# A change to a kernel

A Trainium2 kernel in raw Bass. Each change is traced through the code before it is run; then its result is given, and at the end why.

## The inputs

From the reference program:

~~~python
kernel_name = 'mk_decoder_postln_d1_seqx_r8_0f0d08'
~~~

The reference program's inputs, by name, type and shape:

~~~text
x: float32 [4, 256, 256]
ctx_1024: float32 [4, 256, 128]
L0_attn_Wr: float32 [256, 256]
L0_attn_Wk: float32 [256, 256]
L0_attn_Wv: float32 [256, 256]
L0_attn_Wg: float32 [256, 256]
L0_attn_Wo: float32 [256, 256]
L0_attn_time_decay: float32 [16, 16]
L0_attn_time_first: float32 [16, 16]
L0_attn_tm_k: float32 [256]
L0_attn_tm_v: float32 [256]
L0_attn_tm_r: float32 [256]
L0_attn_tm_g: float32 [256]
L0_attn_ln_w: float32 [256]
L0_attn_ln_b: float32 [256]
L0_xattn_Wq: float32 [128, 128]
L0_xattn_bq: float32 [128]
L0_xattn_Wk: float32 [128, 128]
L0_xattn_bk: float32 [128]
L0_ffn_gate_W_packed: int32 [2048, 128]
L0_ffn_gate_scales: float32 [2048, 8]
L0_ffn_up_W_packed: int32 [2048, 128]
L0_ffn_up_scales: float32 [2048, 8]
L0_ffn_down_W_packed: int32 [256, 1024]
L0_ffn_down_scales: float32 [256, 64]
~~~

## The kernel

This version passes the check below. Parts that the changes do not touch are left out, as marked.

~~~python
from contextlib import ExitStack
import concourse.bass as bass
from concourse import mybir
ALU = mybir.AluOpType
ACT = mybir.ActivationFunctionType
F32 = mybir.dt.float32
F16 = mybir.dt.float16
BF16 = mybir.dt.bfloat16
I32 = mybir.dt.int32
U32 = mybir.dt.uint32
U16 = mybir.dt.uint16
AX = mybir.AxisListType
RMAX = bass.bass_isa.ReduceOp.max
P = 128
B, T, C = 4, 256, 256
N = B * T
D = 16
HPH = P // D
GROUPS = 2
TB = N // GROUPS
GT = TB // P
TILES = N // P
MLP = 2048
NT = MLP // P
PC = 512
EPS = 1e-5
X_UP = 2048.0
W_UP = 4096.0
I_DOWN = 2.0 ** -8
CODE_UP = 2.0 ** 14
V, K, R, G = range(4)
SLOT = {K: 0, R: 1, G: 2, V: 3}
UNITS = [(V, 0, 0), (K, 0, 0), (R, 0, 0), (V, 0, 1), (K, 0, 1), (R, 0, 1), (G, 0, 0), (G, 0, 1)]
UNITS += [(m, 1, h) for m in (V, K, R, G) for h in range(2)]
MIXES = [(m, g) for g in range(GROUPS) for m in (V, K, R, G)]
PASSES = [(g, h) for g in range(GROUPS) for h in range(2)]
SCANS = [(q, j) for q in range(len(PASSES)) for j in range(D)]
SPREADS = [(q, j) for q in range(len(PASSES)) for j in [None] + list(range(D))]
PIECES = [(w, e, f) for w in range(3) for e in range(2) for f in range(2048 // PC)]
UPPIECES = 2 * len(PIECES) // 3
def make_plan():
    plan = [("xx", 0), ("mix", 0), ("mix", 1), ("mix", 2), ("proj", 0), ("parts", 0), ("proj", 1), ("proj", 2),
            ("diag", 0), ("spread", 0), ("spread", 1), ("use", 0), ("spread", 2), ("use", 1)]
    beside = {s: [] for s in range(len(SCANS))}
    beside[0] += [("proj", 3), ("xx", 1), ("mix", 3)]
    beside[1] += [("proj", 4), ("parts", 1), ("mix", 4)]
    beside[2] += [("proj", 5), ("mix", 5)]
    beside[3] += [("proj", 6), ("mix", 6)]
    beside[4] += [("proj", 7)]
    beside[5] += [("mix", 7)]
    for u in range(8, 16):
        beside[u - 2] += [("proj", u)]
    beside[6] += [("codes", 0)]
    beside[7] += [("parts", 2), ("codes", 1)]
    beside[8] += [("parts", 3), ("codes", 2), ("G",)]
    beside[9] += [("scale", 0)]
    beside[11] += [("scale", 1)]
    for d in range(UPPIECES):
        beside[11 + d] += [("piece", d)]
        beside[13 + d] += [("low", d)]
    for i in range(4):
        beside[15 + i] += [("qk", i)]
        beside[20 + i] += [("energy", i)]
        beside[22 + i] += [("exp", i)]
        beside[28 + i] += [("attT", i)]
    beside[26] += [("rowsum",)]
    beside[27] += [("norm",)]
    beside[36] += [("y", 0)]
    beside[39] += [("aff0", 0)]
    beside[40] += [("stat0", 0)]
    beside[42] += [("rows0", 0)]
    beside[44] += [("aff", 0)]
    beside[49] += [("stat1", 0)]
    beside[51] += [("rows1", 0)]
    beside[53] += [("x1T", 0)]
    beside[55] += [("xm", 0)]
    beside[59] += [("stat2", 0)]
    beside[61] += [("rows2", 0)]
    beside[63] += [("x2T", 0), ("x2lo", 0)]
    for s, (q, j) in enumerate(SCANS):
        here = SPREADS.index((q, j))
        upto = SPREADS.index(SCANS[s + 1]) if s + 1 < len(SCANS) else here
        for i in range(here + 1, upto + 1):
            if i + 1 < len(SPREADS):
                plan.append(("spread", i + 1))
            plan.append(("use", i))
        plan += [("scan", s)]
        if s:
            plan.append(("sum", s - 1))
        if j == 2 and q:
            plan.append(("fin", q - 1))
        if j == 8 and q + 1 < len(PASSES):
            plan.append(("diag", q + 1))
        plan += beside[s]
    plan += [("sum", len(SCANS) - 1), ("fin", len(PASSES) - 1)]
    after = {0: [("y", 1), ("aff0", 1)], 1: [("scale", 2), ("stat0", 1)], 2: [("rows0", 1), ("aff", 1)], 5: [("stat1", 1)],
             6: [("rows1", 1)], 7: [("x1T", 1), ("xm", 1)], 9: [("stat2", 1)], 10: [("rows2", 1)], 11: [("x2T", 1), ("x2lo", 1)]}
    down_pieces = list(range(UPPIECES, len(PIECES)))
    for n in range(NT):
        plan.append(("ffn", 0, n))
        if n >= 3 and n - 3 < len(down_pieces):
            plan.append(("piece", down_pieces[n - 3]))
        if 4 <= n < 4 + len(down_pieces):
            plan.append(("low", down_pieces[n - 4]))
        plan += after.get(n, [])
    plan += [("ffn", 1, 0), ("ffn", 1, 1)]
    plan += [("down", 0), ("ffn", 1, 2), ("out", 0)]
    plan += [("ffn", 1, n) for n in range(3, NT)] + [("down", 1), ("out", 1)]
    return plan
PLAN = make_plan()
JOBS = [item for item in PLAN if item[0] in ("proj", "qk", "energy", "attT")]
def decoder_layer(nc, x_chan, x_tok, ctx_chan, w_chan, chan_vecs, ln_vecs, xq_chan, xq_bias,
                  packed, scale_rows_in, scale_rows_out, scale_flat, consts, out):
    with ExitStack() as stack:
        def sb(name, shape, dt=F32):
            return stack.enter_context(nc.sbuf_tensor(name, shape, dt))
        def sem(name):
            return stack.enter_context(nc.semaphore(name))
        region_a = sb("region_a", [P, 8192])
        xT = region_a[:, 0:2048].rearrange("p (h t) -> p h t", h=2)
        xx = region_a[:, 2048:4096].rearrange("p (h t) -> p h t", h=2)
        mix = region_a[:, 4096:8192].rearrange("p (m h t) -> p m h t", m=4, h=2)
# ... lines 123 to 126 left out
        proj = region_b[:, :].rearrange("p (m h t) -> p m h t", m=4, h=2)
        og = proj[:, SLOT[V]]
        inter = [r[:, :].bitcast(F16).rearrange("p (m n t) -> p m n t", m=2, n=NT) for r in (region_b, region_a)]
        region_c = sb("region_c", [P, 8192])
        kv = region_c[:, 0:1024].rearrange("p (s t) -> p s t", s=2)
        state = region_c[:, 1024:3072].rearrange("p (s t) -> p s t", s=4)
        prod = region_c[:, 3072:5120].rearrange("p (s t) -> p s t", s=4)
        flat = region_c[:, 4608:4992].rearrange("p (w n) -> p w n", w=3)
        vparts = region_c[:, 5120:8192].bitcast(BF16).rearrange("p (u m t) -> p u m t", u=4, m=3)
        ztmp = region_c[:, 5120:7168].rearrange("p (n c) -> p n c", n=TILES)
        x1T = region_c[:, 7168:8192].rearrange("p (k t) -> p k t", k=2)
# ... lines 138 to 142 left out
        packed_in = w16[:, 0].rearrange("p e m n -> p (e m n)").bitcast(I32).rearrange("p (w n) -> p w n", w=2)
        packed_down = w16[:, 1, 1].rearrange("p m n -> p (m n)").bitcast(I32)
        early = w16[:, 2].rearrange("p e m n -> p (e m n)").bitcast(F32)
        ctxT = early[:, 0:1024]
        queryT = early[:, 1024:2048]
        keyT = early[:, 2048:3072]
        wqk = early[:, 3072:3328].rearrange("p (m n) -> p m n", m=2)
        diag = early[:, 3328:3840]
        p16 = sb("p16", [P, 3, 2048], U16)
        scales = sb("scales", [P, 3, 2048])
# ... lines 153 to 156 left out
        attT = sb("attT", [P, 2, TILES, P])
        vstack = [sb("vstack0", [96, 4, N], BF16),
                  region_a[0:96, 2048:4096].bitcast(BF16).rearrange("p (q t) -> p q t", q=4)]
        const = sb("const", [P, 636])
        ident = const[:, 0:128]
        head_sum = const[:, 128:256]
        head_pick = const[:, 256:504]
        head_spread = const[:, 504:632]
        lane = const[:, 632:636]
        spread_w = sb("spread_w", [96, 4, P], BF16)
        keep = sb("keep", [P, TB])
        rest = keep
# ... lines 169 to 173 left out
        gm = sb("gm", [P, 8, 3])
# ... lines 175 to 180 left out
        psA = [stack.enter_context(nc.psum_tensor(f"psA{i}", [P, 1024], F32)) for i in range(2)]
        psB = stack.enter_context(nc.psum_tensor("psB", [P, 4, TB], F32))
        job_ps = [psA[0][:, 0:TB], psA[0][:, TB:1024]]
        spread_ps = [psB[:, 0, :], psB[:, 1, :]]
# ... lines 185 to 190 left out
        loaded = {n: sem("loaded_" + n) for n in loads}
# ... lines 192 to 201 left out
        S = {n: sem(n) for n in names}
        def vp_weight(m):
            return ("wv", "wk", "wr", "wg")[m]
        def unit_no(m, g, h):
            return UNITS.index((m, g, h))
        def used_jobs(u):
            return JOBS.index(("proj", u)) + 1
        def og_cols(q):
            g, h = PASSES[q]
            return og[:, h, TB * g:TB * g + TB]
        def unit(m, q):
            g, h = PASSES[q]
            return proj[:, SLOT[m], h, TB * g:TB * g + TB]
        def tiles_of(g):
            return list(range(GT * g, GT * g + GT))
        def ps_tile(g, n):
            return psA[g][:, (n % GT) * C:(n % GT) * C + C]
        def down_tile(g, n):
            return ps_tile(g, n) if g == 0 else psA[n % GT // 2][:, n % 2 * TB:n % 2 * TB + C]
        def out_chunks(g):
            return [tiles_of(g)] if g == 0 else [[n] for n in tiles_of(g)]
        NORMS = []
        for item in PLAN:
# ... lines 225 to 228 left out
        def norm_no(i, g, tiles=None):
            return NORMS.index((i, g, tiles or tiles_of(g)))
        def normals_before(i, g, tiles=None):
            return sum(len(t) for _, _, t in ACT_NORMS[:ACT_NORMS.index((i, g, tiles or tiles_of(g))) + 1])
        ACT_NORMS = []
        for item in PLAN:
# ... lines 235 to 238 left out
        def normals(stage, tiles):
            return normals_before(3, stage[1], tiles)
        block = stack.enter_context(nc.Block())
        @block.sync
        def _(sp):
            def load(dst, src, name):
                sp.dma_start(dst, src).then_inc(loaded[name], 16)
            def load_x(g):
                load(xT[:, :, TB * g:TB * g + TB], x_chan.rearrange("(h p) t -> p h t", p=P)[:, :, TB * g:TB * g + TB],
                     f"x{g}")
            def load_w(m):
                load(wproj[:, m], w_chan[m].rearrange("(k p) n -> p k n", p=P), vp_weight(m))
            def stack_v(u):
                g, h = PASSES[u]
                sp.wait_ge(S["rest2_ready"], u + 1)
                if u == 1:
                    sp.wait_ge(S["mix_ready"], len(MIXES))
                for quad in range(4):
                    for m in range(3):
                        sp.dma_start(vstack[h][32 * m:32 * m + 32, quad, TB * g:TB * g + TB],
                                     vparts[32 * quad:32 * quad + 32, u, m, :]).then_inc(stacked[u][quad], 16)
            load_x(0)
            load(cvec[:, :, :], chan_vecs.rearrange("(h p) v -> p h v", p=P), "cvec")
            load_w(V)
            load_w(K)
            load(const[:, :], consts, "const")
            load_w(R)
            load_x(1)
            stack_v(0)
            load_w(G)
            load(packed_in, packed[0:2].rearrange("w p n -> p w n"), "packed_in")
            load(packed_down, packed[2], "packed_down")
            load(flat, scale_flat.rearrange("w (p n) -> p w n", p=P), "flat")
            stack_v(1)
            for w in range(2):
                for k in range(8):
                    load(scales[16 * k:16 * k + 16, w, :], scale_rows_in[w, k:k + 1, :].broadcast_to([16, 2048]),
                         "scales_in")
            stack_v(2)
            stack_v(3)
            load(ctxT, ctx_chan, "ctx")
            load(wqk, xq_chan.rearrange("m p n -> p m n"), "wqk")
            load(qkb[:, :], xq_bias, "qkb")
            load(wo[:, :, :], w_chan[4].rearrange("(k p) n -> p k n", p=P), "wo")
            load(ln[:, :, :], ln_vecs.partition_broadcast(P), "ln")
            sp.wait_ge(S["job_done"], used_jobs(len(UNITS) - 1))
            load(xtok, x_tok.rearrange("(n p) c -> p n c", p=P), "xtok")
            sp.wait_ge(S["job_used"], len(JOBS))
            for k in range(8):
                load(scales[16 * k:16 * k + 16, 2, :].rearrange("p (c n) -> p c n", c=8),
                     scale_rows_out[:, k, :].partition_broadcast(16), "scales_out")
            stores = 0
            for g in range(GROUPS):
                for tiles in out_chunks(g):
                    stores += 1
                    sp.wait_ge(S["normal_ready"], normals(("out", g), tiles))
                    sp.dma_start(out[P * tiles[0]:P * tiles[-1] + P].rearrange("(n p) c -> p n c", p=P),
                                 ztmp[:, tiles[0]:tiles[-1] + 1, :]).then_inc(S["stored"], 16)
            sp.wait_ge(S["stored"], 16 * stores)
        @block.scalar
        def _(act):
            steps = [0]
            def step(ins):
                steps[0] += 1
                ins.then_inc(act_steps, 1)
            def sqrt(i, g, tiles):
                act.wait_ge(S["var_ready"], norm_no(i, g, tiles) + 1)
                a, b = tiles[0], tiles[-1] + 1
                act.activation(rstd[:, i, a:b], mv[:, i, a:b, 1], ACT.Sqrt, bias=eps[:, 0:1]).then_inc(S["sqrt_done"], 1)
            def normalize(i, g, tiles, dst, src):
                act.wait_ge(S["rows_ready"], norm_no(i, g, tiles) + 1)
                for n in tiles:
                    act.activation(dst(n), src(n), ACT.Identity, bias=shift[:, i, n:n + 1], scale=rstd[:, i, n:n + 1])\
                       .then_inc(S["normal_ready"], 1)
            act.wait_ge(loaded["cvec"], 16)
            step(act.activation(decay[:, :, 0], cvec[:, :, 4], ACT.Exp))
            act.wait_ge(act_steps, steps[0])
# ... lines 316 to 318 left out
            for h in range(2):
                act.activation(decay_ps[:, TB * h:TB * h + TB], keep[:, :], ACT.Copy, scale=decay[:, h, 1:2])\
                   .then_inc(S["decay_set"], 1)
            for item in PLAN:
                kind = item[0]
                if kind in ("proj", "qk", "attT"):
                    job = JOBS.index(item)
                    act.wait_ge(S["job_done"], job + 1)
                    ps = job_ps[job % 2]
                if kind == "proj":
                    m, g, h = UNITS[item[1]]
                    act.activation(proj[:, SLOT[m], h, TB * g:TB * g + TB], ps, ACT.Sigmoid if m == G else ACT.Copy)\
                       .then_inc(S["job_used"], 1)
                elif kind == "parts":
                    u = item[1]
                    g, h = PASSES[u]
                    act.wait_ge(S["job_used"], used_jobs(unit_no(V, g, h)))
                    act.activation(vparts[:, u, 0, :], unit(V, u), ACT.Copy).then_inc(S["high_ready"], 1)
                    act.wait_ge(S["rest1_ready"], u + 1)
                    act.activation(vparts[:, u, 1, :], rest[:, :], ACT.Copy).then_inc(S["mid_ready"], 1)
                elif kind == "codes":
                    w = item[1]
                    act.wait_ge(loaded["packed_down" if w == 2 else "packed_in"], 16)
                    src = packed_down if w == 2 else packed_in[:, w, :]
                    act.activation(p16[:, w, :], src.bitcast(U16)[:, 0:4096:2], ACT.Copy).then_inc(S["codes_ready"], 1)
                elif kind == "scale":
                    w = item[1]
                    act.wait_ge(S["g_ready"], 1)
                    act.wait_ge(loaded["scales_out" if w == 2 else "scales_in"], 16 * (8 if w == 2 else 16))
                    act.activation(scales[:, w, :], scales[:, w, :], ACT.Copy, scale=gm[:, 3, w:w + 1])\
                       .then_inc(S["scale_ready"], 1)
# ... lines 350 to 357 left out
                elif kind == "qk":
                    m, g = item[1] // 2, item[1] % 2
                    act.wait_ge(loaded["qkb"], 16)
                    act.activation((queryT, keyT)[m][:, TB * g:TB * g + TB], ps, ACT.Identity, bias=qkb[:, m:m + 1])\
                       .then_inc(S["job_used"], 1)
                elif kind == "exp":
                    i = item[1]
# ... lines 365 to 403 left out
                elif kind == "ffn":
# ... lines 405 to 408 left out
                        act.wait_ge(S["inter_ready"], s - 1)
                    act.activation(gelu[:, s % 2, :], gate_ps[s % 2], ACT.Gelu_apprx_tanh, scale=gm[:, 4, 0:1])\
                       .then_inc(S["gelu_done"], 1)
                    act.wait_ge(S["inter_ready"], s + 1)
                    act.activation(inter[g][:, 0, n, :], inter32[:, s % 2, :], ACT.Copy).then_inc(S["ihi_ready"], 1)
                elif kind == "out":
                    g = item[1]
                    for tiles in out_chunks(g):
# ... lines 417 to 419 left out
        def _(pool):
            steps = [0]
            def step(ins):
                steps[0] += 1
                ins.then_inc(pool_steps, 1)
            for item in PLAN:
                kind = item[0]
                if kind == "parts":
                    u = item[1]
                    if u == 0:
                        pool.wait_ge(S["decay_set"], 2)
                    if u:
                        pool.wait_ge(S["rest2_ready"], u)
                    pool.wait_ge(S["high_ready"], u + 1)
                    pool.tensor_tensor(rest[:, :], unit(V, u), vparts[:, u, 0, :], ALU.subtract).then_inc(S["rest1_ready"], 1)
                    pool.wait_ge(S["rest1_ready"], u + 1)
                    pool.wait_ge(S["mid_ready"], u + 1)
                    pool.tensor_tensor(vparts[:, u, 2, :], rest[:, :], vparts[:, u, 1, :], ALU.subtract)\
                        .then_inc(S["rest2_ready"], 1)
                elif kind == "G":
                    pool.wait_ge(S["absmax"], 1)
                    pool.partition_all_reduce(gm[:, 1, :], gm[:, 0, :], P, RMAX).then_inc(S["allmax"], 1)
                elif kind == "scan":
                    s = item[1]
                    q, j = SCANS[s]
                    pool.wait_ge(S["state_ready"], s + 1)
                    if s >= 4:
                        pool.wait_ge(S["sum_done"], s - 3)
                    if s == 3:
                        pool.wait_ge(S["absmax"], 1)
                    pool.tensor_tensor(prod[:, s % 4, :], state[:, s % 4, :], unit(R, q), ALU.mult)\
                        .then_inc(S["prod_ready"], 1)
                elif kind == "fin":
                    q = item[1]
                    pool.wait_ge(S["half_read"], q + 1)
                    pool.wait_ge(S["job_used"], used_jobs(unit_no(G, *PASSES[q])))
                    pool.tensor_tensor(og_cols(q), og_cols(q), unit(G, q), ALU.mult).then_inc(S["og_ready"], 1)
                elif kind == "piece":
                    d = item[1]
                    w, e, f = PIECES[d]
                    pool.wait_ge(S["scale_ready"], w + 1)
                    pool.wait_ge(S["bits_ready"], d + 1)
                    if d >= 2:
                        pool.wait_ge(S["lo_ready"], d - 1)
                    pool.tensor_tensor(full[:, d % 2, :], bits[:, 1 + d % 2, :].bitcast(F16),
                                       scales[:, w, PC * f:PC * f + PC], ALU.mult).then_inc(S["full_ready"], 1)
                elif kind == "aff0":
                    g = item[1]
                    pool.wait_ge(loaded["xtok"], 16)
                    pool.wait_ge(loaded["ln"], 16)
                    xg = xtok[:, GT * g:GT * g + GT, :]
                    pool.tensor_tensor(xg, xg, ln[:, 1:2, :].broadcast_to([P, GT, C]), ALU.add).then_inc(S["xlb_ready"], 1)
                elif kind == "aff":
                    g = item[1]
                    zg = ztmp[:, GT * g:GT * g + GT, :]
                    pool.wait_ge(S["normal_ready"], normals_before(0, g))
                    step(pool.tensor_tensor(zg, zg, ln[:, 0:1, :].broadcast_to([P, GT, C]), ALU.mult))
                    pool.wait_ge(pool_steps, steps[0])
                    pool.wait_ge(S["xlb_ready"], g + 1)
                    pool.tensor_tensor(zg, zg, xtok[:, GT * g:GT * g + GT, :], ALU.add).then_inc(S["z_ready"], 1)
        @block.tensor
        def _(pe):
            for item in PLAN:
                kind = item[0]
                if kind in ("proj", "qk", "energy", "attT"):
                    job = JOBS.index(item)
                    ps = job_ps[job % 2]
                    if job >= 2:
                        pe.wait_ge(S["job_used"], job - 1)
                if kind == "proj":
                    m, g, h = UNITS[item[1]]
                    i = MIXES.index((m, g))
                    pe.wait_ge(loaded[vp_weight(m)], 16)
                    pe.wait_ge(S["mix_ready"], i + 1)
                    for k in range(2):
                        mm = pe.matmul(ps, wproj[:, m, k, P * h:P * h + P], mix[:, i % 4, k, :], start=(k == 0), stop=(k == 1))
                    mm.then_inc(S["job_done"], 1)
                elif kind == "qk":
                    m, g = item[1] // 2, item[1] % 2
                    pe.wait_ge(loaded["ctx"], 16)
                    pe.wait_ge(loaded["wqk"], 16)
                    pe.matmul(ps, wqk[:, m, :], ctxT[:, TB * g:TB * g + TB], start=True, stop=True).then_inc(S["job_done"], 1)
                elif kind == "energy":
                    i = item[1]
                    pe.wait_ge(S["job_used"], JOBS.index(("qk", 3)) + 1)
                    for n in (2 * i, 2 * i + 1):
                        mm = pe.matmul(ps[:, (n % 2) * T:(n % 2) * T + T], queryT[:, P * n:P * n + P],
                                       keyT[:, T * (n // 2):T * (n // 2) + T], start=True, stop=True)
                    mm.then_inc(S["job_done"], 1)
                elif kind == "attT":
                    i = item[1]
                    pe.wait_ge(S["att_ready"], 2 * i + 2)
                    for n in range(2):
                        for k in range(2):
                            mm = pe.transpose(ps[:, (2 * n + k) * P:(2 * n + k + 1) * P], att[:, 2 * i + n, P * k:P * k + P],
                                              ident)
                    mm.then_inc(S["job_done"], 1)
                elif kind == "spread":
                    i = item[1]
# ... lines 519 to 522 left out
                    if j is None:
                        pe.wait_ge(loaded["const"], 16)
                        pe.wait_ge(S["diag_ready"], q + 1)
                        mm = pe.matmul(spread_ps[i % 2], head_sum, diag, start=True, stop=True)
                    else:
                        if j % 4 == 0:
                            pe.wait_ge(stacked[q][j // 4], 48)
                        if j == 0:
                            pe.wait_ge(S["spread_w_ready"], 4)
                        mm = pe.matmul(spread_ps[i % 2], spread_w[:, j % 4, :], vstack[h][:, j // 4, TB * g:TB * g + TB],
                                       start=True, stop=True)
                    mm.then_inc(S["spread_done"], 1)
                elif kind == "sum":
                    s = item[1]
# ... lines 537 to 542 left out
                elif kind == "y":
                    g = item[1]
                    pe.wait_ge(loaded["wo"], 16)
                    pe.wait_ge(S["og_ready"], 2 * g + 2)
                    if g == 0:
                        pe.wait_ge(S["job_used"], len(JOBS))
                    for n in tiles_of(g):
                        for k in range(2):
                            mm = pe.matmul(ps_tile(g, n), og[:, k, P * n:P * n + P], wo[:, k, :], start=(k == 0), stop=(k == 1))
                    mm.then_inc(S["y_done"], 1)
                elif kind == "x1T":
                    g = item[1]
                    pe.wait_ge(S["normal_ready"], normals_before(1, g))
                    for k in range(2):
                        for n in tiles_of(g):
                            at = k * TB + (n % GT) * P
                            mm = pe.transpose(psA[g][:, at:at + P], x1[:, n, P * k:P * k + P], ident)
                    mm.then_inc(S["x1T_done"], 1)
                elif kind == "xm":
                    g = item[1]
# ... lines 563 to 610 left out
        def _(dve):
            steps = [0]
            def step(ins):
                steps[0] += 1
                ins.then_inc(vec, 1)
            def own():
                dve.wait_ge(vec, steps[0])
            def stats(i, g, tiles, src):
                for n in tiles:
                    step(dve.bn_stats(lnst[:, n % 2, :], src(n)))
                    own()
                    ins = dve.bn_aggr(mv[:, i, n, :], lnst[:, n % 2, :])
                    if n != tiles[-1]:
                        step(ins)
                ins.then_inc(S["var_ready"], 1)
            def rows(i, g, tiles):
                a, b = tiles[0], tiles[-1] + 1
                dve.wait_ge(S["sqrt_done"], norm_no(i, g, tiles) + 1)
                step(dve.reciprocal(rstd[:, i, a:b], rstd[:, i, a:b]))
                own()
                dve.wait_ge(S["var_ready"], norm_no(i, g, tiles) + 1)
                dve.scalar_tensor_tensor(out=shift[:, i, a:b], in0=mv[:, i, a:b, 0], scalar=-1.0, in1=rstd[:, i, a:b],
                                         op0=ALU.mult, op1=ALU.mult).then_inc(S["rows_ready"], 1)
            kvb = [kv[:, s, :].rearrange("p (b t) -> p b t", t=T) for s in range(2)]
            step(dve.memset(keep[:, :], 1.0))
            own()
            step(dve.memset(keep[:, 0:TB:T], 0.0))
            step(dve.memset(eps[:, :], EPS))
            for s in range(2):
                step(dve.memset(kvb[s][:, :, 0:1], 0.0))
            for item in PLAN:
                kind = item[0]
                if kind == "xx":
                    g = item[1]
                    dve.wait_ge(loaded[f"x{g}"], 16)
                    xb = xT[:, :, TB * g:TB * g + TB].rearrange("p h (b t) -> p h b t", t=T)
                    xxb = xx[:, :, TB * g:TB * g + TB].rearrange("p h (b t) -> p h b t", t=T)
# ... lines 648 to 650 left out
                elif kind == "mix":
# ... lines 652 to 654 left out
                    if i == 0:
                        dve.wait_ge(loaded["cvec"], 16)
                    if i >= 4:
                        dve.wait_ge(S["job_done"], used_jobs(unit_no(m, 0, 1)))
                    for h in range(2):
                        ins = dve.scalar_tensor_tensor(out=mix[:, i % 4, h, :], in0=xx[:, h, TB * g:TB * g + TB],
                                                       scalar=cvec[:, h, m:m + 1], in1=xT[:, h, TB * g:TB * g + TB],
                                                       op0=ALU.mult, op1=ALU.add)
                    ins.then_inc(S["mix_ready"], 1)
                    if i == 2:
                        dve.wait_ge(loaded["const"], 16)
                        for j in range(4):
                            dve.tensor_scalar(spread_w[:, j, :], head_spread[0:96, :], lane[0:96, j:j + 1], None, ALU.mult)\
                               .then_inc(S["spread_w_ready"], 1)
                elif kind == "diag":
                    q = item[1]
                    g, h = PASSES[q]
                    dve.wait_ge(S["job_used"], used_jobs(unit_no(R, g, h)))
                    if q:
                        dve.wait_ge(S["spread_done"], SPREADS.index((q - 1, None)) + 1)
                    dve.scalar_tensor_tensor(out=diag, in0=unit(K, q), scalar=cvec[:, h, 5:6], in1=unit(R, q),
                                             op0=ALU.mult, op1=ALU.mult).then_inc(S["diag_ready"], 1)
                elif kind == "use":
                    i = item[1]
                    q, j = SPREADS[i]
                    dve.wait_ge(S["spread_done"], i + 1)
                    if j is None:
                        if q:
                            dve.wait_ge(S["rest2_ready"], q + 1)
                        dve.tensor_tensor(og_cols(q), spread_ps[i % 2], unit(V, q), ALU.mult).then_inc(S["spread_used"], 1)
                    else:
                        s = SCANS.index((q, j))
                        if s >= 2:
                            dve.wait_ge(S["state_ready"], s - 1)
                        vb = spread_ps[i % 2].rearrange("p (b t) -> p b t", t=T)
                        kb = unit(K, q).rearrange("p (b t) -> p b t", t=T)
                        dve.tensor_tensor(kvb[s % 2][:, :, 1:T], vb[:, :, 0:T - 1], kb[:, :, 0:T - 1], ALU.mult)\
                           .then_inc(S["spread_used"], 1)
                elif kind == "scan":
                    s = item[1]
                    q, j = SCANS[s]
                    h = PASSES[q][1]
                    dve.wait_ge(S["spread_used"], SPREADS.index((q, j)) + 1)
                    if s == 0:
                        dve.wait_ge(S["decay_set"], 2)
                        own()
                    if s >= 4:
                        dve.wait_ge(S["prod_ready"], s - 3)
                    dve.tensor_tensor_scan(state[:, s % 4, :], decay_ps[:, TB * h:TB * h + TB], kv[:, s % 2, :], 0.0,
                                           ALU.mult, ALU.add).then_inc(S["state_ready"], 1)
                    if s == 1:
                        dve.wait_ge(loaded["flat"], 16)
                        dve.tensor_reduce(gm[:, 0, :], flat, AX.X, ALU.max, apply_absolute_value=True)\
                           .then_inc(S["absmax"], 1)
                elif kind == "fin":
                    q = item[1]
                    dve.wait_ge(S["sum_done"], D * (q + 1))
                    dve.wait_ge(S["spread_used"], SPREADS.index((q, None)) + 1)
                    dve.tensor_tensor(og_cols(q), sum_ps[q % 2], og_cols(q), ALU.add).then_inc(S["half_read"], 1)
                elif kind == "G":
# ... lines 715 to 721 left out
                    own()
                    dve.tensor_scalar(gm[:, 3, :], gm[:, 5, :], W_UP * CODE_UP, None, ALU.mult).then_inc(S["g_ready"], 1)
                    step(dve.tensor_scalar(gm[:, 4, 0:1], gm[:, 2, 0:1], 1.0 / (X_UP * W_UP), None, ALU.mult))
                    step(dve.tensor_scalar(gm[:, 4, 1:2], gm[:, 5, 0:1], I_DOWN / (X_UP * W_UP), None, ALU.mult))
# ... lines 726 to 729 left out
                elif kind == "piece":
# ... lines 731 to 733 left out
                    if d == 0:
                        dve.wait_ge(S["mix_ready"], len(MIXES))
                    else:
                        dve.wait_ge(S["bits_ready"], d)
# ... lines 738 to 786 left out
                elif kind == "ffn":
# ... lines 788 to 792 left out
                        dve.wait_ge(S["ilo_ready"], s - 1)
                    dve.scalar_tensor_tensor(out=inter32[:, s % 2, :], in0=up_ps[s % 2], scalar=gm[:, 4, 1:2],
                                             in1=gelu[:, s % 2, :], op0=ALU.mult, op1=ALU.mult).then_inc(S["inter_ready"], 1)
                    if s == 0:
                        dve.wait_ge(S["og_ready"], len(PASSES))
                    if s == NT // 2:
                        dve.wait_ge(S["y_done"], 2)
# ... lines 800 to 817 left out
def kernel(**inputs):
# ... lines 819 to 823 left out
    def hidden_order(w):
        return w.reshape(w.shape[0], 8, P, 2).transpose(0, 1, 3, 2).reshape(w.shape[0], MLP)
    def dim_major(w):
        return w.reshape(2, HPH, D, -1).transpose(0, 2, 1, 3).reshape(c, -1)
    x = a["x"].reshape(n, c)
    gate, up, down = (a[f"L0_ffn_{m}_W_packed"] for m in ("gate", "up", "down"))
    sg, su, sd = (a[f"L0_ffn_{m}_scales"] for m in ("gate", "up", "down"))
    lanes = np.arange(P)
    to_sum = (lanes[:, None] // D == lanes[None, :] % HPH).astype(np.float32)
    pick = np.zeros((P, 248), np.float32)
    pick[lanes, 120 + lanes // D] = 1.0
    consts = np.concatenate([np.eye(P, dtype=np.float32), to_sum, pick, to_sum.T,
                             (lanes[:, None] // HPH % 4 == np.arange(4)[None, :]).astype(np.float32)], axis=1)
    data = {
        "x_chan": x.T,
        "x_tok": x,
# ... lines 840 to 856 left out
    for name, value in data.items():
        value = np.ascontiguousarray(value)
        arrays[name] = value
        args.append(nc.dram_tensor(name, value.shape, mybir.dt.from_np(value.dtype), kind="ExternalInput").ap())
    args.append(nc.dram_tensor("out", (n, c), F32, kind="ExternalOutput").ap())
# ... lines 862 to 865 left out
~~~

## The check

Each version is built for the chip and then run in the instruction-level simulator with its race detector on. The run must end, and the outputs must be finite and agree with the reference within bounds. A version can fail by a data race, a semaphore race, a deadlock, NaN or inf, wrong values, a read of memory that it has not written, or a refusal by the build. The simulator fills memory that was never written with NaN and refuses most reads of bytes that still belong to an earlier tile.

## Change 1, to the kernel above

~~~diff
--- before.py
+++ after.py
@@ -35,79 +35,66 @@
 MIXES = [(m, g) for g in range(GROUPS) for m in (V, K, R, G)]
 PASSES = [(g, h) for g in range(GROUPS) for h in range(2)]
 SCANS = [(q, j) for q in range(len(PASSES)) for j in range(D)]
-SPREADS = [(q, j) for q in range(len(PASSES)) for j in [None] + list(range(D))]
+FIRST = 4
+SPREADS = [(0, j) for j in (*range(6), None, *range(6, D))]
+SPREADS += [(q, j) for q in range(1, len(PASSES)) for j in (None, *range(D))]
 PIECES = [(w, e, f) for w in range(3) for e in range(2) for f in range(2048 // PC)]
 UPPIECES = 2 * len(PIECES) // 3
+BESIDE = {
+    ("proj", 3): 0, ("xx", 1): 0, ("mix", 3): 1, ("high", 0): -1, ("mid", 0): 0, ("diag", 0): 2,
+    ("proj", 4): 1, ("high", 1): 2, ("mid", 1): 3, ("mix", 4): 2, ("proj", 5): 3, ("mix", 5): 3,
+    ("proj", 6): 4, ("mix", 6): 5, ("proj", 7): 6, ("mix", 7): 7, ("flat",): 4, ("G",): 8,
+    ("codes", 0): 6, ("codes", 1): 7, ("codes", 2): 9, ("scale", 0): 10, ("scale", 1): 12,
+    ("high", 2): 11, ("mid", 2): 12, ("high", 3): 13, ("mid", 3): 14, ("scale", 2): 66,
+    ("rowsum",): 38, ("norm",): 39,
+    ("y", 0): 36, ("aff0", 0): 36, ("stat0", 0): 38, ("rows0", 0): 40, ("aff", 0): 41, ("stat1", 0): 44, ("rows1", 0): 46,
+    ("x1T", 0): 48, ("xm", 0): 50, ("stat2", 0): 53, ("rows2", 0): 55, ("x2T", 0): 57, ("x2lo", 0): 58,
+    ("y", 1): 65, ("aff0", 1): 60, ("stat0", 1): 66, ("rows0", 1): 67, ("aff", 1): 68, ("stat1", 1): 69, ("rows1", 1): 70,
+    ("x1T", 1): 71, ("xm", 1): 72, ("stat2", 1): 74, ("rows2", 1): 75, ("x2T", 1): 76, ("x2lo", 1): 77,
+    ("down", 0): 81, ("out", 0): 82, ("down", 1): 96, ("out", 1): 96,
+}
+for u in range(8, 16):
+    BESIDE[("proj", u)] = u
+for d in range(len(PIECES)):
+    BESIDE[("piece", d)] = 11 + d if d < UPPIECES else 67 + d - UPPIECES
+    BESIDE[("low", d)] = BESIDE[("piece", d)] + 2
+for i in range(4):
+    BESIDE[("qk", i)] = 17 + i
+    BESIDE[("energy", i)] = 22 + 2 * i
+    BESIDE[("exp", i)] = 24 + 2 * i
+    BESIDE[("attT", i)] = 32 + i
+BESIDE[("rowsum",)] = 31
+BESIDE[("norm",)] = 31
+LAG = {("pool", "high"): 1, ("pool", "mid"): 1, ("pool", "piece"): 1, ("act", "piece"): 1, ("vector", "energy"): 1,
+       ("tensor", "sum"): 1, ("act", "proj"): 0.5, ("act", "split"): 1, ("vector", "split"): 1}
 def make_plan():
-    plan = [("xx", 0), ("mix", 0), ("mix", 1), ("mix", 2), ("proj", 0), ("parts", 0), ("proj", 1), ("proj", 2),
-            ("diag", 0), ("spread", 0), ("spread", 1), ("use", 0), ("spread", 2), ("use", 1)]
-    beside = {s: [] for s in range(len(SCANS))}
-    beside[0] += [("proj", 3), ("xx", 1), ("mix", 3)]
-    beside[1] += [("proj", 4), ("parts", 1), ("mix", 4)]
-    beside[2] += [("proj", 5), ("mix", 5)]
-    beside[3] += [("proj", 6), ("mix", 6)]
-    beside[4] += [("proj", 7)]
-    beside[5] += [("mix", 7)]
-    for u in range(8, 16):
-        beside[u - 2] += [("proj", u)]
-    beside[6] += [("codes", 0)]
-    beside[7] += [("parts", 2), ("codes", 1)]
-    beside[8] += [("parts", 3), ("codes", 2), ("G",)]
-    beside[9] += [("scale", 0)]
-    beside[11] += [("scale", 1)]
-    for d in range(UPPIECES):
-        beside[11 + d] += [("piece", d)]
-        beside[13 + d] += [("low", d)]
-    for i in range(4):
-        beside[15 + i] += [("qk", i)]
-        beside[20 + i] += [("energy", i)]
-        beside[22 + i] += [("exp", i)]
-        beside[28 + i] += [("attT", i)]
-    beside[26] += [("rowsum",)]
-    beside[27] += [("norm",)]
-    beside[36] += [("y", 0)]
-    beside[39] += [("aff0", 0)]
-    beside[40] += [("stat0", 0)]
-    beside[42] += [("rows0", 0)]
-    beside[44] += [("aff", 0)]
-    beside[49] += [("stat1", 0)]
-    beside[51] += [("rows1", 0)]
-    beside[53] += [("x1T", 0)]
-    beside[55] += [("xm", 0)]
-    beside[59] += [("stat2", 0)]
-    beside[61] += [("rows2", 0)]
-    beside[63] += [("x2T", 0), ("x2lo", 0)]
+    plan = [(-2, item) for item in (("xx", 0), ("mix", 0), ("mix", 1), ("mix", 2), ("proj", 0), ("proj", 1), ("proj", 2),
+                                    ("spread", 0), ("spread", 1), ("use", 0), ("spread", 2), ("use", 1))]
     for s, (q, j) in enumerate(SCANS):
         here = SPREADS.index((q, j))
         upto = SPREADS.index(SCANS[s + 1]) if s + 1 < len(SCANS) else here
         for i in range(here + 1, upto + 1):
-            if i + 1 < len(SPREADS):
-                plan.append(("spread", i + 1))
-            plan.append(("use", i))
-        plan += [("scan", s)]
-        if s:
-            plan.append(("sum", s - 1))
-        if j == 2 and q:
-            plan.append(("fin", q - 1))
+            if i + 1 < len(SPREADS) and i > 1:
+                plan.append((s, ("spread", i + 1)))
+            if i > 1:
+                plan.append((s, ("use", i)))
+        plan += [(s, ("scan", s)), (s + 1, ("sum", s))]
+        if j == 3 and q:
+            plan.append((s, ("fin", q - 1)))
         if j == 8 and q + 1 < len(PASSES):
-            plan.append(("diag", q + 1))
-        plan += beside[s]
-    plan += [("sum", len(SCANS) - 1), ("fin", len(PASSES) - 1)]
-    after = {0: [("y", 1), ("aff0", 1)], 1: [("scale", 2), ("stat0", 1)], 2: [("rows0", 1), ("aff", 1)], 5: [("stat1", 1)],
-             6: [("rows1", 1)], 7: [("x1T", 1), ("xm", 1)], 9: [("stat2", 1)], 10: [("rows2", 1)], 11: [("x2T", 1), ("x2lo", 1)]}
-    down_pieces = list(range(UPPIECES, len(PIECES)))
-    for n in range(NT):
-        plan.append(("ffn", 0, n))
-        if n >= 3 and n - 3 < len(down_pieces):
-            plan.append(("piece", down_pieces[n - 3]))
-        if 4 <= n < 4 + len(down_pieces):
-            plan.append(("low", down_pieces[n - 4]))
-        plan += after.get(n, [])
-    plan += [("ffn", 1, 0), ("ffn", 1, 1)]
-    plan += [("down", 0), ("ffn", 1, 2), ("out", 0)]
-    plan += [("ffn", 1, n) for n in range(3, NT)] + [("down", 1), ("out", 1)]
-    return plan
-PLAN = make_plan()
+            plan.append((s, ("diag", q + 1)))
+    plan.append((len(SCANS) - 1, ("fin", len(PASSES) - 1)))
+    for g in range(GROUPS):
+        for n in range(NT):
+            t = len(SCANS) + NT * g + n
+            plan += [(t, ("ffn", g, n)), (t, ("split", g, n))]
+    plan += [(t + 0.5, item) for item, t in BESIDE.items()]
+    return sorted(plan, key=lambda entry: entry[0])
+TIMED_PLAN = make_plan()
+PLAN = [item for _, item in TIMED_PLAN]
+def plan_of(engine):
+    timed = [(t + LAG.get((engine, item[0]), 0), item) for t, item in TIMED_PLAN]
+    return [item for _, item in sorted(timed, key=lambda entry: entry[0])]
 JOBS = [item for item in PLAN if item[0] in ("proj", "qk", "energy", "attT")]
 def decoder_layer(nc, x_chan, x_tok, ctx_chan, w_chan, chan_vecs, ln_vecs, xq_chan, xq_bias,
                   packed, scale_rows_in, scale_rows_out, scale_flat, consts, out):
@@ -131,7 +118,7 @@
         kv = region_c[:, 0:1024].rearrange("p (s t) -> p s t", s=2)
         state = region_c[:, 1024:3072].rearrange("p (s t) -> p s t", s=4)
         prod = region_c[:, 3072:5120].rearrange("p (s t) -> p s t", s=4)
-        flat = region_c[:, 4608:4992].rearrange("p (w n) -> p w n", w=3)
+        flat = region_c[:, 7424:7808].rearrange("p (w n) -> p w n", w=3)
         vparts = region_c[:, 5120:8192].bitcast(BF16).rearrange("p (u m t) -> p u m t", u=4, m=3)
         ztmp = region_c[:, 5120:7168].rearrange("p (n c) -> p n c", n=TILES)
         x1T = region_c[:, 7168:8192].rearrange("p (k t) -> p k t", k=2)
@@ -146,6 +133,7 @@
         ctxT = early[:, 0:1024]
         queryT = early[:, 1024:2048]
         keyT = early[:, 2048:3072]
+        first_w = queryT[:, 0:FIRST * P].rearrange("p (j n) -> p j n", j=FIRST)
         wqk = early[:, 3072:3328].rearrange("p (m n) -> p m n", m=2)
         diag = early[:, 3328:3840]
         p16 = sb("p16", [P, 3, 2048], U16)
@@ -157,12 +145,12 @@
         attT = sb("attT", [P, 2, TILES, P])
         vstack = [sb("vstack0", [96, 4, N], BF16),
                   region_a[0:96, 2048:4096].bitcast(BF16).rearrange("p (q t) -> p q t", q=4)]
-        const = sb("const", [P, 636])
+        const = sb("const", [P, 640])
         ident = const[:, 0:128]
         head_sum = const[:, 128:256]
         head_pick = const[:, 256:504]
         head_spread = const[:, 504:632]
-        lane = const[:, 632:636]
+        lane = const[:, 632:640]
         spread_w = sb("spread_w", [96, 4, P], BF16)
         keep = sb("keep", [P, TB])
         rest = keep
@@ -266,14 +254,15 @@
             load_x(1)
             stack_v(0)
             load_w(G)
-            load(packed_in, packed[0:2].rearrange("w p n -> p w n"), "packed_in")
-            load(packed_down, packed[2], "packed_down")
             load(flat, scale_flat.rearrange("w (p n) -> p w n", p=P), "flat")
+            for w in range(2):
+                load(packed_in[:, w, :], packed[w], "packed_in")
             stack_v(1)
             for w in range(2):
                 for k in range(8):
                     load(scales[16 * k:16 * k + 16, w, :], scale_rows_in[w, k:k + 1, :].broadcast_to([16, 2048]),
                          "scales_in")
+            load(packed_down, packed[2], "packed_down")
             stack_v(2)
             stack_v(3)
             load(ctxT, ctx_chan, "ctx")
@@ -319,7 +308,7 @@
             for h in range(2):
                 act.activation(decay_ps[:, TB * h:TB * h + TB], keep[:, :], ACT.Copy, scale=decay[:, h, 1:2])\
                    .then_inc(S["decay_set"], 1)
-            for item in PLAN:
+            for item in plan_of("act"):
                 kind = item[0]
                 if kind in ("proj", "qk", "attT"):
                     job = JOBS.index(item)
@@ -329,16 +318,20 @@
                     m, g, h = UNITS[item[1]]
                     act.activation(proj[:, SLOT[m], h, TB * g:TB * g + TB], ps, ACT.Sigmoid if m == G else ACT.Copy)\
                        .then_inc(S["job_used"], 1)
-                elif kind == "parts":
+                elif kind == "high":
                     u = item[1]
                     g, h = PASSES[u]
+                    if u == 3:
+                        act.wait_ge(S["absmax"], 1)
                     act.wait_ge(S["job_used"], used_jobs(unit_no(V, g, h)))
                     act.activation(vparts[:, u, 0, :], unit(V, u), ACT.Copy).then_inc(S["high_ready"], 1)
+                elif kind == "mid":
+                    u = item[1]
                     act.wait_ge(S["rest1_ready"], u + 1)
                     act.activation(vparts[:, u, 1, :], rest[:, :], ACT.Copy).then_inc(S["mid_ready"], 1)
                 elif kind == "codes":
                     w = item[1]
-                    act.wait_ge(loaded["packed_down" if w == 2 else "packed_in"], 16)
+                    act.wait_ge(loaded["packed_down" if w == 2 else "packed_in"], 16 if w == 2 else 32)
                     src = packed_down if w == 2 else packed_in[:, w, :]
                     act.activation(p16[:, w, :], src.bitcast(U16)[:, 0:4096:2], ACT.Copy).then_inc(S["codes_ready"], 1)
                 elif kind == "scale":
@@ -409,7 +402,12 @@
                         act.wait_ge(S["inter_ready"], s - 1)
                     act.activation(gelu[:, s % 2, :], gate_ps[s % 2], ACT.Gelu_apprx_tanh, scale=gm[:, 4, 0:1])\
                        .then_inc(S["gelu_done"], 1)
+                elif kind == "split":
+                    g, n = item[1:]
+                    s = NT * g + n
                     act.wait_ge(S["inter_ready"], s + 1)
+                    if s == 0:
+                        act.wait_ge(S["og_ready"], len(PASSES))
                     act.activation(inter[g][:, 0, n, :], inter32[:, s % 2, :], ACT.Copy).then_inc(S["ihi_ready"], 1)
                 elif kind == "out":
                     g = item[1]
@@ -422,9 +420,9 @@
             def step(ins):
                 steps[0] += 1
                 ins.then_inc(pool_steps, 1)
-            for item in PLAN:
+            for item in plan_of("pool"):
                 kind = item[0]
-                if kind == "parts":
+                if kind == "high":
                     u = item[1]
                     if u == 0:
                         pool.wait_ge(S["decay_set"], 2)
@@ -432,6 +430,8 @@
                         pool.wait_ge(S["rest2_ready"], u)
                     pool.wait_ge(S["high_ready"], u + 1)
                     pool.tensor_tensor(rest[:, :], unit(V, u), vparts[:, u, 0, :], ALU.subtract).then_inc(S["rest1_ready"], 1)
+                elif kind == "mid":
+                    u = item[1]
                     pool.wait_ge(S["rest1_ready"], u + 1)
                     pool.wait_ge(S["mid_ready"], u + 1)
                     pool.tensor_tensor(vparts[:, u, 2, :], rest[:, :], vparts[:, u, 1, :], ALU.subtract)\
@@ -445,8 +445,8 @@
                     pool.wait_ge(S["state_ready"], s + 1)
                     if s >= 4:
                         pool.wait_ge(S["sum_done"], s - 3)
-                    if s == 3:
-                        pool.wait_ge(S["absmax"], 1)
+                    if j == 0:
+                        pool.wait_ge(S["job_used"], used_jobs(unit_no(R, *PASSES[q])))
                     pool.tensor_tensor(prod[:, s % 4, :], state[:, s % 4, :], unit(R, q), ALU.mult)\
                         .then_inc(S["prod_ready"], 1)
                 elif kind == "fin":
@@ -479,7 +479,7 @@
                     pool.tensor_tensor(zg, zg, xtok[:, GT * g:GT * g + GT, :], ALU.add).then_inc(S["z_ready"], 1)
         @block.tensor
         def _(pe):
-            for item in PLAN:
+            for item in plan_of("tensor"):
                 kind = item[0]
                 if kind in ("proj", "qk", "energy", "attT"):
                     job = JOBS.index(item)
@@ -524,11 +524,13 @@
                         pe.wait_ge(loaded["const"], 16)
                         pe.wait_ge(S["diag_ready"], q + 1)
                         mm = pe.matmul(spread_ps[i % 2], head_sum, diag, start=True, stop=True)
+                    elif q == 0 and j < FIRST:
+                        pe.wait_ge(S["spread_w_ready"], 4 + FIRST)
+                        pe.wait_ge(S["job_used"], used_jobs(0))
+                        mm = pe.matmul(spread_ps[i % 2], first_w[:, j, :], unit(V, q), start=True, stop=True)
                     else:
                         if j % 4 == 0:
                             pe.wait_ge(stacked[q][j // 4], 48)
-                        if j == 0:
-                            pe.wait_ge(S["spread_w_ready"], 4)
                         mm = pe.matmul(spread_ps[i % 2], spread_w[:, j % 4, :], vstack[h][:, j // 4, TB * g:TB * g + TB],
                                        start=True, stop=True)
                     mm.then_inc(S["spread_done"], 1)
@@ -638,7 +640,7 @@
             step(dve.memset(eps[:, :], EPS))
             for s in range(2):
                 step(dve.memset(kvb[s][:, :, 0:1], 0.0))
-            for item in PLAN:
+            for item in plan_of("vector"):
                 kind = item[0]
                 if kind == "xx":
                     g = item[1]
@@ -663,6 +665,9 @@
                     ins.then_inc(S["mix_ready"], 1)
                     if i == 2:
                         dve.wait_ge(loaded["const"], 16)
+                        for j in range(FIRST):
+                            dve.tensor_scalar(first_w[:, j, :], head_spread, lane[:, 4 + j:5 + j], None, ALU.mult)\
+                               .then_inc(S["spread_w_ready"], 1)
                         for j in range(4):
                             dve.tensor_scalar(spread_w[:, j, :], head_spread[0:96, :], lane[0:96, j:j + 1], None, ALU.mult)\
                                .then_inc(S["spread_w_ready"], 1)
@@ -679,13 +684,14 @@
                     q, j = SPREADS[i]
                     dve.wait_ge(S["spread_done"], i + 1)
                     if j is None:
-                        if q:
-                            dve.wait_ge(S["rest2_ready"], q + 1)
+                        dve.wait_ge(S["rest2_ready"], q + 1)
                         dve.tensor_tensor(og_cols(q), spread_ps[i % 2], unit(V, q), ALU.mult).then_inc(S["spread_used"], 1)
                     else:
                         s = SCANS.index((q, j))
                         if s >= 2:
                             dve.wait_ge(S["state_ready"], s - 1)
+                        if j == 0:
+                            dve.wait_ge(S["job_used"], used_jobs(unit_no(K, *PASSES[q])))
                         vb = spread_ps[i % 2].rearrange("p (b t) -> p b t", t=T)
                         kb = unit(K, q).rearrange("p (b t) -> p b t", t=T)
                         dve.tensor_tensor(kvb[s % 2][:, :, 1:T], vb[:, :, 0:T - 1], kb[:, :, 0:T - 1], ALU.mult)\
@@ -702,10 +708,10 @@
                         dve.wait_ge(S["prod_ready"], s - 3)
                     dve.tensor_tensor_scan(state[:, s % 4, :], decay_ps[:, TB * h:TB * h + TB], kv[:, s % 2, :], 0.0,
                                            ALU.mult, ALU.add).then_inc(S["state_ready"], 1)
-                    if s == 1:
-                        dve.wait_ge(loaded["flat"], 16)
-                        dve.tensor_reduce(gm[:, 0, :], flat, AX.X, ALU.max, apply_absolute_value=True)\
-                           .then_inc(S["absmax"], 1)
+                elif kind == "flat":
+                    dve.wait_ge(loaded["flat"], 16)
+                    dve.tensor_reduce(gm[:, 0, :], flat, AX.X, ALU.max, apply_absolute_value=True)\
+                       .then_inc(S["absmax"], 1)
                 elif kind == "fin":
                     q = item[1]
                     dve.wait_ge(S["sum_done"], D * (q + 1))
@@ -793,6 +799,9 @@
                         dve.wait_ge(S["ilo_ready"], s - 1)
                     dve.scalar_tensor_tensor(out=inter32[:, s % 2, :], in0=up_ps[s % 2], scalar=gm[:, 4, 1:2],
                                              in1=gelu[:, s % 2, :], op0=ALU.mult, op1=ALU.mult).then_inc(S["inter_ready"], 1)
+                elif kind == "split":
+                    g, n = item[1:]
+                    s = NT * g + n
                     if s == 0:
                         dve.wait_ge(S["og_ready"], len(PASSES))
                     if s == NT // 2:
@@ -833,7 +842,8 @@
     pick = np.zeros((P, 248), np.float32)
     pick[lanes, 120 + lanes // D] = 1.0
     consts = np.concatenate([np.eye(P, dtype=np.float32), to_sum, pick, to_sum.T,
-                             (lanes[:, None] // HPH % 4 == np.arange(4)[None, :]).astype(np.float32)], axis=1)
+                             (lanes[:, None] // HPH % 4 == np.arange(4)[None, :]).astype(np.float32),
+                             (lanes[:, None] // HPH == np.arange(FIRST)[None, :]).astype(np.float32)], axis=1)
     data = {
         "x_chan": x.T,
         "x_tok": x,
~~~

### Trace

1. The hunks, in order.
- Plan: `SPREADS` puts pass 0's `None` after six spreads. `BESIDE` and `LAG` give every engine its own order, and `parts` and `ffn` are divided into `high`/`mid` and `ffn`/`split`.
- Buffers: `flat` moves to `region_c[:, 7424:7808]`, `first_w` aliases `queryT[:, 0:512]`, and `const` grows to 640 columns.
- SP: `flat` is loaded earlier, `packed_in` becomes two DMAs, and `packed_down` is loaded later.
- Act: `high`, `mid` and `split` are separate, `absmax` is awaited at u == 3, and codes wait for 32.
- Pool: `high`/`mid` are separate, the `absmax` wait at s == 3 goes, and a `job_used` wait at j == 0 comes.
- PE: the spreads j < 4 of pass 0 read `first_w` and `unit(V, 0)`, and the old `spread_w_ready` wait goes.
- DVE: writes `first_w`, has its own `flat` item, waits for `rest2_ready` in every pass, waits for K at j == 0, and has `split`.
- Host: four more one-hot columns in `consts`.

2. Constants. 128+128+248+128+4+4 = 640, which matches `const`. `first_w[a, b]` is nonzero where b//16 == a%8 and a//8 == j, so the spread picks lane 8j+head, as the stacked form does for quad 0. `spread_w_ready` receives 4+4 = 8 increments and PE waits for `4 + FIRST` = 8. PE's later spreads need no second wait, since they follow the same engine's wait.

3. Does anyone overwrite `first_w` too early? `queryT` is written by act's `qk`, which waits for that job's `job_done`. PE issues `qk` 0 at 17.5, after spreads 0 to 3, and the Trainium skill's TensorE page says that matmuls complete in program order. Closed by `act.wait_ge(S["job_done"], job + 1)`.

4. `flat` at 7424:7808. `vparts` gives each u 3·512 bf16 = 768 fp32 columns: u0 is 5120:5888, u1 5888:6656, u2 6656:7424, u3 7424:8192. `flat` therefore lies under u3, m 0 and part of m 1. Act waits for `absmax` before `high` 3, and `absmax` follows the DVE read. `prod` slot 3 no longer overlaps `flat`, so dropping pool's s == 3 wait is sound.

5. First trips of the new orders. Act: `proj` 0 to 2 at -1.5, `high` 0 at -0.5, `mid` 0 at 0.5, `proj` 3 at 1.0. Pool: `scan` 0 at 0, `high` 0 at 0.5, `scan` 1, `mid` 0 at 1.5. PE: spread 4 falls in s = 2 and waits for `stacked[0][1]`, which needs `rest2_ready` 1 from pool's `mid` 0. That needs scans 0 and 1 only, and their spreads 0 and 1 need no stack. No cycle.
Spread 6 is the `None` of pass 0, issued at s = 4; `diag` 0 stands at 2.5 on DVE. Its use at s = 5 waits for `spread_done` 7, which covers the four PE reads of `unit(V, 0)` before `og_cols(0)` overwrites them, and for `rest2_ready` 1, which covers pool's read.

6. SP order. `codes` 2 on act at 9.5 needs `packed_down`, queued behind `stack_v(1)`, which needs `rest2_ready` 2 (pool `mid` 1 at 4.5) and `mix_ready` 8 (DVE `mix` 7 at 7.5, needing PE's `proj` 7 at 6.5). None of these needs `codes` 2. Both `packed_in` DMAs are covered by the wait for 32.

7. A middle trip: sum s lies at s+2 on PE, pool's scan s needs `sum_done` s-3, and `fin` q-1 on DVE at j == 3 is reached after sum 16q-1 at 16q+1. These close. `piece` 2 and `low` 0 both lie at 13.5 on DVE; `low` 0 is inserted first, so pool's `lo_ready` wait for piece 2 is met.

8. The last trip: sum 63 has time 64, hence 65 on PE, after `("ffn", 0, 0)` at 64. Could the `ffn` wait need `fin` 3, which needs `sum_done` 64? PE's `ffn` lines and the bank map of `gate_ps`, `up_ps` and `sum_ps` are left out. This stays open and is not a finding.

9. Split. Act's `split` 0 now waits for `og_ready` 4 before writing `inter[0]` over `proj`. DVE keeps `og_ready` at s == 0 and `y_done` 2 at s == 8, where the low half reaches slot V (column 6144). `split` s precedes `ffn` s+1 on act, so the two-slot rotation of `inter32` holds. `down` 1 at 96.5 follows `split` 31, which lands at 96.

10. Waits lost with moved reads: who waits for `stacked[0][0]`? `stack_v(0)` still issues, for quad 0, three DMAs that read `vparts[0:32, 0, m, :]` and increment `stacked[0][0]`. The only printed wait on that family is `pe.wait_ge(stacked[q][j // 4], 48)` under `j % 4 == 0`. For q = 0 and j = 0 the new `elif q == 0 and j < FIRST` branch is taken instead. Pass 0 therefore waits for `stacked[0][1]`, `[2]` and `[3]`, never `[0]`. Before the change j = 0 made that wait.

11. Does anything reuse those bytes? `ztmp` is `region_c[:, 5120:7168]`. Its tiles 0 to 2 are 5120:5888, exactly `vparts` u0, and tile 3 reaches 6144. Group 0's first norm fills `zg`, and pool's `aff` reads and rewrites it: `pool.tensor_tensor(zg, zg, ...)` for `ztmp[:, 0:4, :]`. These writes cover partitions 0 to 31, the source of the three quad-0 DMAs. Their ancestors are `og_ready`, `y_done`, `rows_ready` and later loads, none of which carries `stacked[0][0]`.

12. Do quads 1 to 3, issued later on the same SP queue, stand in for quad 0? The Trainium skill's DMA page says completion is not FIFO per issuing engine, and gives the completion semaphore as the ordering that an author has. It also says that when a later descriptor in one queue of one SDMA engine completes, an earlier one has finished reading. Equal 32-partition shapes give k = 16 for both, so on silicon the source reads are probably over. That is a property of one engine's queue, not a recorded order between the quad-0 DMAs and the `ztmp` writers. A detector that orders a DMA only by its semaphore sees a DMA read and a later compute write with nothing between them. The values would still be right.

13. Weighing. The quad-0 transfer, still issued with its wait removed, leaves a read of `vparts` u0 unordered with the `ztmp` writes, on every schedule. The open point of step 8 could give a hang, but it rests on unseen lines. Against a failure stands a detector that credits queue order. The forecast is a data race on `region_c` columns 5120:5888, partitions 0 to 31.

Verdict before the run: it fails with a data race (chance of passing: 36 in 100).

### Result

The version passed the check.

## Why change 1 passed

A near version deadlocked:

~~~text
DeadlockException: Deadlock detected!
simulate(): machine quiescent with 40 timeline(s) still parked — deadlock:
  Core 0: DVE waits for PE, PE waits for PL, PL waits for DVE.
  Core 0: DVE is stuck at I-2936 (EventSemaphore, just before kernel.py:719): sum_done (Sem152) is 63 and must be >= 64. PE I-1391 (Matmult, kernel.py:543) would add 1, but comes 8 instructions after I-1382, where PE is stuck.
  Core 0: PE is stuck at I-
~~~

From that version to this one:

~~~diff
--- before.py
+++ after.py
@@ -50,5 +50,5 @@
     ("y", 0): 36, ("aff0", 0): 36, ("stat0", 0): 38, ("rows0", 0): 40, ("aff", 0): 41, ("stat1", 0): 44, ("rows1", 0): 46,
     ("x1T", 0): 48, ("xm", 0): 50, ("stat2", 0): 53, ("rows2", 0): 55, ("x2T", 0): 57, ("x2lo", 0): 58,
-    ("y", 1): 64, ("aff0", 1): 60, ("stat0", 1): 65, ("rows0", 1): 66, ("aff", 1): 67, ("stat1", 1): 69, ("rows1", 1): 70,
+    ("y", 1): 65, ("aff0", 1): 60, ("stat0", 1): 66, ("rows0", 1): 67, ("aff", 1): 68, ("stat1", 1): 69, ("rows1", 1): 70,
     ("x1T", 1): 71, ("xm", 1): 72, ("stat2", 1): 74, ("rows2", 1): 75, ("x2T", 1): 76, ("x2lo", 1): 77,
     ("down", 0): 81, ("out", 0): 82, ("down", 1): 96, ("out", 1): 96,
~~~

The place that could break most easily is PE's order at the end of the scans. `("sum", 63)` is planned at 64, and `LAG` `("tensor", "sum"): 1` makes it 65. The line that keeps the order right is `("y", 1): 65`, which becomes 65.5, after the sum.

In the near version `("y", 1): 64` gave 64.5, so PE met `pe.wait_ge(S["og_ready"], 2 * g + 2)` with g = 1, value 4, before issuing sum 63. The fourth `og_ready` comes from pool's `fin` 3, which waits for `half_read` 4. DVE's `fin` 3 supplies that only after `dve.wait_ge(S["sum_done"], D * (q + 1))`, value 64. The message shows the ring: DVE waits for PE, PE for PL, PL for DVE, with `sum_done` at 63. PE's wait is cut off in the message; `y` 1 is the likely place. The rule comes from the code: an engine must not wait for a result that depends on its own later instruction.

The dropped wait on `stacked[0][0]` drew no race. The DMA page supports that order: in one queue of one SDMA engine, a later descriptor's completion means an earlier one has finished reading. Equal 32-partition shapes use the same 16 engines, and PE still waits for later quads.

On a chip. No chip run of this version is shown, and a pass in the simulator leaves that open.

The trace in hindsight. Step 12 is the step that went wrong. It cited the rule that an earlier descriptor "has finished reading", granted equal shapes with k = 16, then set that order aside as not recorded and described "A detector that orders a DMA only by its semaphore". Step 13 forecast as if that detector were the one in use. Nothing printed says so. The remaining waits on `stacked[0][1]` to `[0][3]`, on the same queue after quad 0, already ordered the `vparts` reads before the `ztmp` writes. Step 11 is right that no listed ancestor of the writers carries `stacked[0][0]`, but `og_ready` carries the waits on the later quads. Step 13's claim that the read is unordered "on every schedule" is therefore false. That the detector credits this queue order is likely; the pass does not name the pair.

Step 8 computed 65 for sum 63 but compared it only with `("ffn", 0, 0)`. No step placed `("y", 1)`: 65.5 against 65, with `og_ready` 4 needing `sum_done` 64, shows both the margin and the real risk. The hang step 8 left open did not occur in the passing version.

To carry over. When engines get separately shifted orders of one plan, compute each item's position on its own engine and check that every wait's chain of producers lies earlier there. Before calling a dropped DMA wait a race on the source, test whether waits on later same-shape DMAs of that queue already show that its reads are finished.
